# A change to a kernel

A Trainium2 kernel in raw Bass. Each change is traced through the code before it is run; then its result is given, and at the end why.

## The inputs

From the reference program:

~~~python
kernel_name = 'mk_gnn_ffn_d2_gnn_r8_5d7cdc'
~~~

The reference program's inputs, by name, type and shape:

~~~text
x: float32 [1250, 1024]
src: int32 [21250]
dst: int32 [21250]
L0_gnn_W_self0: float32 [1024, 1024]
L0_gnn_W_neigh0: float32 [1024, 1024]
L0_gnn_b0: float32 [1024]
L0_gnn_W_self1: float32 [1024, 1024]
L0_gnn_W_neigh1: float32 [1024, 1024]
L0_gnn_b1: float32 [1024]
L0_ffn_G1_R: float32 [1, 32, 4, 32]
L0_ffn_G2_R: float32 [4, 16, 1, 16]
L0_ffn_G1_I: float32 [1, 32, 4, 32]
L0_ffn_G2_I: float32 [4, 16, 1, 16]
L0_ffn_bias_real: float32 [512]
L0_ffn_bias_imag: float32 [512]
L1_gnn_W: float32 [1024, 1024]
L1_gnn_a: float32 [1, 2048]
L1_ffn_norm_weight: float32 [1024]
L1_ffn_router_weight: float32 [8, 1024]
L1_ffn_gate_up_weight: float32 [8, 704, 1024]
L1_ffn_down_weight: float32 [8, 1024, 352]
L1_ffn_residual_alpha: float32 []
~~~

## The kernel

This version passes the check below. Parts that the changes do not touch are left out, as marked.

~~~python
import numpy as np
import concourse.bass as bass
from concourse import mybir
from contextlib import ExitStack
F32 = mybir.dt.float32
F32R = mybir.dt.float32r
ALU = mybir.AluOpType
ACT = mybir.ActivationFunctionType
AX = mybir.AxisListType
N, P, D = 1250, 125, 1024
T, K, H = N // P, D // 128, D // 2
BASE = 16512
W_BYTES = K * D * 4
DG = D + 2
G_BYTES = -(-T * DG * 4 // 32) * 32
RAW_AT = 0
WH_AT = RAW_AT + W_BYTES
WL_AT = WH_AT + W_BYTES
GH_AT = WL_AT + W_BYTES
GL_AT = GH_AT + G_BYTES
LOCAL_AT = GL_AT + G_BYTES
# ... lines 22 to 27 stand in the diff
    def __call__(self, name, shape, dt=F32):
        size = 2 if dt == mybir.dt.float16 else 4
        for s in shape[1:]:
            size *= s
        t = self.nc.alloc_sbuf_tensor_at(f"{self.name}_{name}", shape, dt, offset=BASE + self.at)
        self.at += -(-size // 32) * 32
        return t
class Consts:
    SLOTS = 4
    def __init__(self, nc):
        place = Map(nc, CONST_AT, "const")
        self.ident = place("ident", [128, 128])
        self.square = place("square", [128, 128], mybir.dt.int32)
        self.power, self.eps = place("power", [P, 1]), place("eps", [P, 1])
        self.dinv = place("dinv", [P, T])
        self.raw = Map(nc, RAW_AT, "const")("raw", [128, self.SLOTS, D])
        self.raw_loaded = [nc.alloc_semaphore(f"const_raw_loaded{i}") for i in range(self.SLOTS)]
    def load_slice(self, eng, w, n):
        slot = n % self.SLOTS
        rows = w[n % K * 128:(n % K + 1) * 128, :]
# ... lines 48 to 50 left out
LANDED = 32
def move_rows(eng, to, rows, landed):
    for part in (slice(0, 112), slice(112, P)):
        eng.dma_start(to[part], rows[part]).then_inc(landed, 16)
def load_counts(eng, counts, counts_by_src, done, t):
    move_rows(eng, counts[:, :, :].bitcast(F32), counts_by_src[bass.ds(t, 1), :, :, :].rearrange("o s k d -> (o s) k d"), done)
class Dense:
    SLOTS = Consts.SLOTS
    UNFOLDED = 3
    def __init__(self, nc, const, ctx, weights, wh, wl, gh, gl, counts, scores):
        self.nc, self.const, self.weights = nc, const, weights
        self.wh, self.wl, self.gh, self.gl, self.scores = wh, wl, gh, gl, scores
        bank = lambda s: ctx.enter_context(nc.psum_tensor(f"dense_{s}", [128, 512], F32))
        self.own = [[bank(f"own{u}{j}") for j in range(2)] for u in range(2)]
        self.agg = [[bank(f"agg{u}{j}") for j in range(2)] for u in range(2)]
        self.turned = [self.agg[0][r][:, 0:4 * P].rearrange("p (k n) -> p k n", n=P) for r in range(2)]
        local = Map(nc, RAW_AT, "dense")
        self.raw, self.raw_loaded = const.raw, const.raw_loaded
        local.at += 4 * D * self.SLOTS
        self.unfold_at = local.at
        self.bias_row = local("bias_row", [P, D])
        self.x_own = local("x_own", [P, D])
        self.mean = [local(f"mean{j}", [P, H]) for j in range(2)]
        self.y = local("y", [P, D])
        assert local.at <= WH_AT, local.at
        local = Map(nc, self.unfold_at, "dense")
        self.att_row = local("att_row", [P, 2, D])
        self.products = [local(f"products{j}", [P, 2, H]) for j in range(2)]
        assert local.at <= WH_AT, local.at
        local = Map(nc, LOCAL_AT, "dense")
        self.counts = [counts, Map(nc, local.at, "dense")("counts", [P, T, P], F32R)]
        self.xt = [local(f"xt{u}", [128, 2, K, P], F32R) for u in range(2)]
        self.x = [local(f"x{u}", [P, D]) for u in range(2)]
        self.ident = const.ident[0:P, 0:P]
        self.power, self.eps, self.dinv = const.power, const.eps, const.dinv
        self.waits = local("waits", [P, 1])
        self.stats = [local(f"stats{u}", [P, 12]) for u in range(2)]
        self.moments = [local(f"moments{u}", [P, 2]) for u in range(2)]
        self.rstd = [local(f"rstd{u}", [P, 1]) for u in range(2)]
        self.score_parts = local("score_parts", [P, 2, 2, 2])
        assert local.at <= HANDED_AT, local.at
        local = Map(nc, GL_AT, "dense_ffn")
        local.at = GL_AT + G_BYTES - 6 * 4 * D
        self.ffn_bias = local("bias_row", [P, D])
        self.biased = [local(f"biased{u}", [P, D]) for u in range(2)]
        self.xn = local("xn", [P, D])
        self.ffn_y = [local(f"y{u}", [P, D]) for u in range(2)]
# ... lines 98 to 100 left out
    def __init__(self, nc, d, name, index, before):
        sem = lambda s: nc.alloc_semaphore(f"{name}_{s}")
        self.d, self.index, self.before = d, index, before
        self.next_unfolded = index + 1 == d.UNFOLDED
        self.high, self.low, self.used = sem("w_high"), sem("w_low"), sem("w_used")
# ... lines 106 to 125 left out
    def __init__(self, nc, d, name, index, before, xt_in, counts_by_src, counts_loaded, bias, residual, out):
        sem = lambda s: nc.alloc_semaphore(f"{name}_{s}")
        self.d, self.before, self.after = d, before, None
        if before is not None:
            before.after = self
        self.xt_in, self.counts_by_src, self.counts_loaded = xt_in, counts_by_src, counts_loaded
        self.bias, self.residual, self.out = bias, residual, out
        self.w = WeightSlices(nc, d, name, index, before.w if before is not None else None)
        self.once = sem("once")
        self.xt_loaded = sem("xt_loaded")
        self.x_loaded = sem("x_loaded")
        self.own_ready = sem("own_ready")
        self.w.last_used = self.own_ready
        self.agg_ready = sem("agg_ready")
        self.mean_scaled = sem("mean_scaled")
        self.x_biased = sem("x_biased")
        self.mean_ready = sem("mean_ready")
        self.y_ready = sem("y_ready")
        self.y_stored = sem("y_stored")
# ... lines 145 to 155 left out
        def loads_of(t, first, side=None):
# ... lines 157 to 276 left out
        def neighbours(t, u, first, pair=None):
# ... lines 278 to 335 left out
class Project:
    def __init__(self, nc, d, name, index, before, rows, result, normalize=False, relu=False, xt_out=None,
                 bias=None, out=None, score_w=None, counts_ahead=None, unfold=None):
        sem = lambda s: nc.alloc_semaphore(f"{name}_{s}")
        self.d, self.before, self.after = d, before, None
        before.after = self
        self.rows, self.result, self.normalize, self.relu = rows, result, normalize, relu
        self.xt_out, self.bias, self.out, self.score_w = xt_out, bias, out, score_w
        self.counts_ahead, self.unfold = counts_ahead, unfold
        self.w = WeightSlices(nc, d, name, index, before.w)
        self.x_loaded = [sem(f"x_loaded{u}") for u in range(2)]
        self.xt_high = sem("xt_high")
        self.xt_low = sem("xt_low")
        if xt_out is not None:
            self.xt_stored = [sem(f"xt_stored{u}") for u in range(2)]
        if normalize:
            self.stats_ready = sem("stats_ready")
            self.moments_ready = sem("moments_ready")
            self.rstd_ready = sem("rstd_ready")
            self.var_eps = sem("var_eps")
            self.xn_ready = sem("xn_ready")
        self.turned_ready = sem("turned_ready")
        self.acc_ready = sem("acc_ready")
        self.w.last_used = self.acc_ready
        if result != "residual":
            self.acc_high = sem("acc_high")
            self.acc_free = sem("acc_free")
        if result != "split":
            self.extra = sem("extra")
        if result == "scores":
            self.scored = sem("scored")
            self.score_ready = sem("score_ready")
        if result == "residual":
            self.biased_ready = sem("biased_ready")
            self.y_ready = sem("y_ready")
            self.y_stored = [sem(f"y_stored{u}") for u in range(2)]
        if unfold is not None:
            self.unfold_zeroed = sem("unfold_zeroed")
            self.trains_loaded = sem("trains_loaded")
            self.unfold_step = sem("unfold_step")
            self.unfold_stored = sem("unfold_stored")
# ... lines 377 to 404 left out
    def sync(self, sp):
        def step(pair, u):
# ... lines 407 to 409 left out
        if isinstance(self.before, Aggregate):
# ... lines 411 to 415 left out
            step(0, 1)
            self.before.out_stored(sp, T - 1)
        else:
            step(0, 0)
# ... lines 420 to 425 stand in the diff
        if isinstance(self.after, Project):
# ... lines 427 to 469 left out
    def unfold_all(self, pool):
        C, B, E = 4, 32, 16
        KT, HB = H // 128, B // 2
        train1, train2, w_out = self.unfold
        local = Map(self.d.nc, self.d.unfold_at, "unfold")
        first = local("first", [128, 2, KT, C, B])
# ... lines 476 to 537 left out
    def scalar(self, act):
# ... lines 539 to 549 left out
        if self.result == "scores":
            for u in range(2):
                act.wait_ge(self.before.y_stored[u], LANDED * (T // 2))
        self.result_high(act, 0, 0)
        with act.Fori(0, T // 2 - 1) as pair:
            for u in range(2):
                self.store_y(act, pair * 2 + u, u)
# ... lines 557 to 562 stand in the diff
        self.result_high(act, T - 1, 1)
        self.store_y(act, T - 1, 1)
    def stats_of(self, dve, t, u, pair):
        d = self.d
        dve.wait_ge(self.x_loaded[u], LANDED * (pair + 1))
# ... lines 568 to 589 left out
    def turn_low(self, dve, t, u):
        d = self.d
        for r in range(2):
            dve.wait_ge(self.xt_high, 2 * t + r + 1)
            low, high = d.xt[u][:, 1, 4 * r:4 * r + 4, :], d.xt[u][:, 0, 4 * r:4 * r + 4, :].bitcast(F32)
# ... lines 595 to 599 left out
    def result_of(self, dve, t, u, pair):
        d = self.d
        for j in range(2):
# ... lines 603 to 609 left out
            else:
# ... lines 611 to 618 left out
                low = d.gl[0:P, bass.ds(t, 1), cols].rearrange("p o n -> p (o n)")
# ... lines 620 to 624 left out
    def vector(self, dve):
# ... lines 626 to 638 left out
        with dve.Fori(0, T // 2 - 1) as pair:
            for u in range(2):
                self.stats_of(dve, pair * 2 + (u + 2), u, pair + 1)
                self.apply(dve, pair * 2 + (u + 2), u)
                self.result_of(dve, pair * 2 + u, u, pair)
# ... lines 644 to 650 stand in the diff
        self.result_of(dve, T - 1, 1, T // 2 - 1)
    def turn(self, pe, t, u, pair):
# ... lines 653 to 655 left out
        else:
            pe.wait_ge(self.x_loaded[u], LANDED * (pair + 1))
# ... lines 658 to 665 left out
    def tensor(self, pe):
# ... lines 667 to 691 left out
        def products_last():
            pe.wait_ge(self.y_ready if self.result == "residual" else self.acc_free, 2 * T - 4)
            pe.wait_ge(self.xt_low, T)
            for k in range(K):
                if k == K // 2 and isinstance(self.after, Project):
                    self.after.turn(pe, 0, 0, 0)
                for j in range(2):
                    ins = slice_of(1, j, k)
                    if k == K - 1:
                        ins.then_inc(self.acc_ready, 1)
# ... lines 702 to 708 left out
        with pe.Fori(1, T // 2 - 1) as pair:
            for u in range(2):
                t = pair * 2 + u
                products(t, u, 0, False)
                self.turn(pe, t + 1, 1 - u, pair + u)
# ... lines 714 to 726 stand in the diff
        self0 = Aggregate(nc, d, "self0", 0, None, xt0, counts_by_src, counts_loaded[0], bias0, None, h0)
        self0.stored_rows, self0.stored_counts = stored_rows, stored_counts
        neigh1 = Project(nc, d, "neigh1", 1, self0, h0, "split", relu=True, xt_out=xt1,
                         counts_ahead=(counts, counts_by_src, counts_loaded[1][0]), unfold=(train1, train2, w_ffn))
# ... lines 731 to 736 stand in the diff
        def _(sp):
            for s in stages:
                s.sync(sp)
        @block.gpsimd
        def _(pool):
            for s in stages:
                s.gpsimd(pool)
        @block.scalar
        def _(act):
            for s in stages:
                s.scalar(act)
        @block.vector
        def _(dve):
            for s in stages:
                s.vector(dve)
        @block.tensor
        def _(pe):
            for s in stages:
                s.tensor(pe)
# ... lines 756 to 760 left out
STEP = 4
# ... lines 762 to 766 left out
WINDOWS = N // WINDOW
WQ = WINDOW * T
WINDOW_SLOT = [0, 1, 0, 1, 2]
def count_project_phase(nc, name, const, edges_dst_chunks, edges_src_cols, edges_dst_cols, first_w, next_w, rows, xt_out,
                        wh, wl, gh, gl, counts_by_src, counts_by_dst, counts_ahead):
    sem = lambda s: nc.alloc_semaphore(f"{name}_{s}")
    W_PARTS = 4
    ROUNDS = [(0, 4), (4, 4), (8, 2)]
    PARTS = {0: [(0, 0, 0, WINDOW)], 1: [(0, WINDOW, 0, WINDOW)], 2: [(0, 2 * WINDOW, 0, WINDOW // 2), (1, 0, WINDOW // 2, WINDOW // 2)],
             3: [(1, WINDOW // 2, 0, WINDOW)], 4: [(1, WINDOW // 2 + WINDOW, 0, WINDOW)]}
    with ExitStack() as ctx:
        ps = lambda s, shape: ctx.enter_context(nc.psum_tensor(f"{name}_{s}", shape, F32))
        local = Map(nc, RAW_AT, name)
        hot_row = local("hot_row", [128, RING, WQ], F16)
        hot_column = local("hot_column", [128, RING, P + 3], F16)
        local.at = max(local.at, RAW_AT + 4 * D * (const.SLOTS + 1))
# ... lines 783 to 785 left out
        base = local("base", [128, WINDOWS])
# ... lines 787 to 799 left out
        local = Map(nc, LOCAL_AT, name)
# ... lines 801 to 806 left out
        local = Map(nc, GH_AT, name)
# ... lines 808 to 824 left out
        first, after, last, packed = (local(s, [WINDOWS, 1]) for s in ("first", "after", "last", "packed"))
        assert local.at <= GH_AT + row_nine, local.at
        w_raw = Map(nc, GL_AT, name)("w_raw", [128, K, D])
        ident = const.ident
        counted = [ps(f"counted{b}", [128, 512]) for b in range(2)]
        acc = [ps(f"acc{j}", [128, 512]) for j in range(2)]
        turned = [ps(f"turned{r}", [128, 4, P]) for r in range(2)]
        count_turned = [ps(f"count_turned{b}", [128, 512]) for b in range(2)]
        made = sem("made")
        const_made = sem("const_made")
        consts = sem("consts")
# ... lines 836 to 855 left out
        acc_ready = sem("acc_ready")
# ... lines 857 to 870 left out
        fixed = lambda t: isinstance(t, int)
# ... lines 872 to 1265 left out
EXPERTS, TOP, HID = 8, 2, 352
BLOCK = 128
BLOCKS = (TOP * N + EXPERTS * (BLOCK - 1) + EXPERTS) // BLOCK
SLOT_BLOCKS = BLOCKS + 3
# ... lines 1270 to 1281 left out
class ExpertBuffers:
    FIRST_SIDE = 1
    def __init__(self, nc):
        place = Map(nc, RAW_AT, "expert")
        self.up_raw = place("up_raw", [128, K, 2 * HID])
        self.low_at = place.at
        place = Map(nc, SIDE_AT, "expert")
        w = place("w", [128, 2, SIDE_N], F32R)
        self.up_w = w[:, :, 0:UP_N].rearrange("p s (a k n) -> p s a k n", a=2, k=K)
        self.down_w = w[:, :, UP_N:SIDE_N].rearrange("p s (a k n) -> p s a k n", a=2, k=HK)
        assert place.at == DOWN_RAW_AT
        self.down_raw = place("down_raw", [128, HK, D])
        self.late_at = place.at
        place = Map(nc, GATHERED_AT, "expert")
        self.x = place("x", [BLOCK, 2, D])
        self.plan = place("plan", [1, PLAN], I32)
        self.index = place("index", [128, SLOT_BLOCKS], I32)
        self.row = place("row", [128, SLOT_BLOCKS], I32)
        self.share = place("share", [128, SLOT_BLOCKS])
        assert place.at <= HANDED_AT, place.at
        self.gathered = nc.alloc_semaphore("expert_gathered")
    def load_up(self, eng, gate_up_t, e, p, done):
        k0, k1 = PIECES[p][0]
        eng.dma_start(self.up_raw[:, k0:k1, :],
                      gate_up_t[bass.ds(e, 1), :, k0 * 2 * HID:k1 * 2 * HID].rearrange("o p (k n) -> (o p) k n", n=2 * HID)).then_inc(done, 16)
    def load_down(self, eng, down_t, e, d, done):
        eng.dma_start(self.down_raw[0:HROWS[d], d, :],
                      down_t[bass.ds(e, 1), d * 128:d * 128 + HROWS[d], :].rearrange("o p n -> (o p) n")).then_inc(done, 16)
    def load_piece(self, eng, gate_up_t, down_t, e, p, done):
        ups, downs = PIECES[p]
        if ups:
            self.load_up(eng, gate_up_t, e, p, done)
        for d in downs:
# ... lines 1315 to 1337 stand in the diff
        low = local("low", [P, D])
        nw_row = local("nw_row", [P, D])
        h = [local(f"h{u}", [P, D]) for u in range(2)]
        scale = local("scale", [P, 1])
# ... lines 1342 to 1348 left out
        before = local("before", [P, T, E])
# ... lines 1350 to 1363 left out
        first = local("first", [P, E + 1])
# ... lines 1365 to 1374 left out
        weight_one = local("weight_one", [P, T])
# ... lines 1376 to 1382 stand in the diff
        filled16 = local("filled16", [P, T * TOP, 2, SLOT_BLOCKS], F16)
        assert local.at <= al_at, local.at
# ... lines 1385 to 1391 stand in the diff
        small = lambda s: [local(f"{s}{u}", [P, 1]) for u in range(2)]
# ... lines 1393 to 1395 left out
        both, base_scale, mean_part, base_bias = small("both"), small("base_scale"), small("mean_part"), small("base_bias")
# ... lines 1397 to 1402 left out
        acc = [[ps(f"acc{u}{b}", [128, 512]) for b in range(3)] for u in range(2)]
        turned_banks = [ps(f"turned{r}", [128, 512]) for r in range(2)]
        turned = [bank[:, 0:4 * P].rearrange("p (k n) -> p k n", n=P) for bank in turned_banks]
        logit_ps = turned_banks[1][0:P, 4 * P:4 * P + EXPERTS]
        place_ps = [acc[0][b] for b in range(2)]
# ... lines 1408 to 1418 stand in the diff
        weight_ready = sem("weight_ready")
        ph_ready = sem("ph_ready")
        pl_ready = sem("pl_ready")
        acc_ready = sem("acc_ready")
# ... lines 1423 to 1461 left out
        def tiles(eng, step):
            for t in range(3):
                step(t, t % 2, t // 2)
            with eng.Fori(0, (T - 6) // 2) as i:
                step(i * 2 + 3, 1, i + 1)
                step(i * 2 + 4, 0, i + 2)
            for t in range(T - 3, T):
                step(t, t % 2, t // 2)
# ... lines 1470 to 1475 stand in the diff
            sp.dma_start(nw_row[:, :], norm_w.broadcast_to([P, D])).then_inc(once, 16)
            sp.dma_start(router[:, :, :], router_t.rearrange("p (k e) -> p k e", e=EXPERTS)).then_inc(once, 16)
            sp.dma_start(scale[:, :], alpha.broadcast_to([P, 1])).then_inc(once, 16)
            def load_counts(t, u):
                move_rows(sp, counts[u][:, :, :], counts_by_dst[bass.ds(t, 1), :, :, :].rearrange("o d k s -> (o d) k s"), counts_loaded[u])
            def load_x(t, u):
                move_rows(sp, x[u][:, :], node_rows(rows, t), x_loaded[u])
            def store_token(t, u):
# ... lines 1484 to 1491 stand in the diff
                    sp.wait_ge(weight_ready, t + 2)
                    load_counts(t + 3, 1 - u)
                if not (fixed(t) and t == 0):
                    finish(t - 1, 1 - u, q + u - 1)
            def finish(t, u, q):
                store_token(t, u)
                sp.wait_ge(base_ready, t + 1)
                move_rows(sp, node_rows(base, t), x[u][:, :], base_stored[u])
# ... lines 1500 to 1507 stand in the diff
            tiles(sp, step)
            sp.wait_ge(acc_ready, 3 * T)
            for d, p in enumerate((2, 3, 3)):
                buffers.load_down(sp, down_t, 0, d, raw_loaded[p])
            finish(T - 1, 1, T // 2 - 1)
            for u in range(2):
                sp.wait_ge(token_stored[u], LANDED * (T // 2))
                sp.wait_ge(base_stored[u], LANDED * (T // 2))
            sp.wait_ge(buffers.gathered, 32)
        @block.gpsimd
        def _(pool):
            pool.iota(square[:, :], pattern=[[1, P]], base=0, channel_multiplier=-1).then_inc(made, 1)
            for tile, value in ((power, -0.5), (eps, 1e-5), (eps_rms, 1e-6), (one, 1.0), (zero, 0.0)):
                pool.memset(tile[:, :], value).then_inc(made, 1)
            for c, sign in enumerate((1.0, -1.0)):
                pool.memset(eps_two[:, c:c + 1], sign * 1e-5).then_inc(made, 1)
# ... lines 1524 to 1534 stand in the diff
                def then(ins):
# ... lines 1536 to 1551 left out
                pool.tensor_tensor(both[u][:, :], rstd[u][:, :], rrms[u][:, :], ALU.mult).then_inc(both_ready, 1)
                then(pool.tensor_tensor(base_scale[u][:, :], rstd[u][:, :], one[:, :], ALU.add))
                then(pool.tensor_tensor(mean_part[u][:, :], mean, rstd[u][:, :], ALU.mult))
                pool.tensor_tensor(base_bias[u][:, :], zero[:, :], mean_part[u][:, :], ALU.subtract).then_inc(bias_ready, 1)
                if fixed(t) and t == T - 3:
                    route_numbers()
            def route_numbers():
                for tile, pattern, start, by_partition in (
                        (expert_i[:, :], [[1, E]], 0, 0), (node_i[:, :], [[P, T]], 0, 1), (steps_i[:, :], [[BLOCK, T]], 0, 0),
                        (ahead_i[:, :, :], [[1, E + 1], [-1, E]], 0, 0), (place_no_i[:, :], [[1, 128]], 0, 0),
                        (block_no_i[:, :], [[1, SLOT_BLOCKS]], 0, 0), (spare_i[:, :], [[0, 1]], N, 1),
                        (less_spare_i[:, :], [[0, 1]], -N, -1), (block_i[:, :, :], [[1, BLOCKS], [0, E]], 0, 0),
# ... lines 1564 to 1571 stand in the diff
            pool.wait_ge(index_made, 1)
            pool.tensor_tensor(zero[:, :], mean_part[0][:, :], mean_part[0][:, :], ALU.subtract)
            for side in range(2):
                pool.indirect_dma_start(buffers.x[:, side, :], None, tokens,
# ... lines 1576 to 1585 stand in the diff
            def edge_high(t, u):
                act.wait_ge(weight_ready, t + 1)
                if not (fixed(t) and t < 2):
                    act.wait_ge(acc_ready, 3 * t - 3)
                act.activation(ph[u][:, :, :], weight[:, :, :], ACT.Copy).then_inc(ph_ready, 1)
# ... lines 1591 to 1604 left out
            def make_base(t, u):
                act.wait_ge(bias_ready, t + 1)
                act.activation(x[u][:, :], x[u][:, :], ACT.Identity, bias=base_bias[u][:, 0:1],
                               scale=base_scale[u][:, 0:1]).then_inc(base_ready, 1)
# ... lines 1609 to 1619 left out
            def step(t, u, q):
# ... lines 1621 to 1630 left out
                if ahead:
                    edge_exp(t + 2)
                evict(t, u, 2)
                act.wait_ge(acc_free, 3 * t + 3)
# ... lines 1635 to 1643 stand in the diff
                if ups:
                    ins = act.activation(buffers.up_w[:, side, 0, slice(*ups), :], buffers.up_raw[:, slice(*ups), :], ACT.Copy)
                for d in downs:
                    ins = act.activation(buffers.down_w[:, side, 0, d, :], buffers.down_raw[:, d, :], ACT.Copy)
                ins.then_inc(w_high, 1)
            def widen(n, rows):
                act.wait_ge(at_ready, n)
                act.activation(at32[:, rows, :], at16[:, rows, :], ACT.Copy).then_inc(at32_ready, 1)
# ... lines 1652 to 1664 left out
            act.activation(ratio[:, :], behind[:, :], ACT.Exp).then_inc(ratio_ready, 1)
            widen(1, slice(0, SETTLED * TOP))
            act.wait_ge(filled_ready, 1)
            act.activation(filled16[:, :, 0, :], filled[:, :, :], ACT.Copy).then_inc(filled16_ready, 1)
            widen(2, slice(SETTLED * TOP, T * TOP))
# ... lines 1670 to 1685 stand in the diff
                dve.wait_ge(ph_ready, t + 1)
                dve.tensor_tensor(pl[u][:, :, :], weight[:, :, :], ph[u][:, :, :].bitcast(F32), ALU.subtract).then_inc(pl_ready, 1)
            def step(t, u, q):
# ... lines 1689 to 1691 left out
                dve.wait_ge(acc_ready, 3 * t + 1)
                dve.tensor_tensor(total[u][:, :], acc[u][2][0:P, width(2):THIRD], eps_two[:, :], ALU.add).then_inc(total_ready, 1)
# ... lines 1694 to 1709 left out
                if not (fixed(t) and t < 2):
                    dve.wait_ge(token_stored[u], LANDED * q)
                    dve.wait_ge(turned_ready, t - 1)
                dve.scalar_tensor_tensor(token[u][:, :], x[u][:, :], moments[u][:, 0:1], nw_row[:, :],
                                         ALU.subtract, ALU.mult).then_inc(centred_ready, 1)
                if ahead:
# ... lines 1716 to 1725 stand in the diff
                ins.then_inc(route_step, 1)
                if wait:
# ... lines 1728 to 1746 left out
            def chosen(t0, t1):
# ... lines 1748 to 1753 left out
                S = [P, (t1 - t0) * TOP, E]
# ... lines 1755 to 1760 left out
            def rank_in_expert(t0, t1, ps):
                some = slice(t0 * TOP, t1 * TOP)
                nt = t1 - t0
                S = [P, nt, TOP, E]
# ... lines 1765 to 1768 left out
                S = [P, nt * TOP, T - 1]
# ... lines 1770 to 1773 left out
                S = [P, nt * TOP, 128]
# ... lines 1775 to 1802 left out
            S = [P, E, T]
# ... lines 1804 to 1806 left out
            S = [P, E + 1, E]
# ... lines 1808 to 1811 left out
            S = [P, T * TOP, E]
# ... lines 1813 to 1816 left out
            S = [P, T * TOP, SLOT_BLOCKS]
# ... lines 1818 to 1836 left out
            dve.tensor_tensor(filled_share[:, :, :], filled[:, :, :],
                              shares[:, :, :].rearrange("p t j -> p (t j)").unsqueeze(2).broadcast_to(S), ALU.mult).then_inc(filled_share_ready, 1)
# ... lines 1839 to 1841 left out
            then(dve.tensor_copy(buffers.row[:, 1:], row_f[:, 1:]), False)
            for p in range(len(PIECES)):
                low_half(p)
            dve.wait_ge(shared, 1)
# ... lines 1846 to 1868 stand in the diff
                ins.then_inc(acc_ready, 1)
            def turn(t, u):
                pe.wait_ge(token_ready, t + 1)
# ... lines 1872 to 1878 stand in the diff
                for k in range(K):
                    ins = pe.matmul(logit_ps, token_t[:, k, :], router[:, k, :], start=k == 0, stop=k == K - 1)
# ... lines 1881 to 1886 stand in the diff
                third(t, u, 2)
                if not (fixed(t) and t < 2):
                    route(t - 2)
            tiles(pe, step)
            def ranks(t0, t1, ps):
                n = (t1 - t0) * E
                rows = lambda tile: tile[:, t0:t1, :].rearrange("p t e -> p (t e)")
                pe.matmul(ps[0:P, 0:n], below[:, :], rows(picked), start=True, stop=False)
                pe.matmul(ps[0:P, 0:n], ones[:, :], rows(before), start=False, stop=True).then_inc(placed, 1)
# ... lines 1896 to 1919 left out
def expert_phase(nc, name, const, buffers, tokens, gate_up_t, down_t, out):
    sem = lambda s: nc.alloc_semaphore(f"{name}_{s}")
    E, KU, W2 = EXPERTS, K, 2 * HID
    with ExitStack() as ctx:
        ps = lambda s, shape: ctx.enter_context(nc.psum_tensor(f"{name}_{s}", shape, F32))
        up_w, down_w, up_raw, down_raw, plan = buffers.up_w, buffers.down_w, buffers.up_raw, buffers.down_raw, buffers.plan
        index, x, ident = buffers.index, buffers.x, const.ident
        local = Map(nc, buffers.low_at, name)
# ... lines 1928 to 1930 left out
        local = Map(nc, buffers.late_at, name)
# ... lines 1932 to 1942 left out
        turned = [ps(f"turned{r}", [128, 4, BLOCK]) for r in range(2)]
        ht_ps = ps("ht_ps", [128, HK, BLOCK])
        made = sem("made")
# ... lines 1946 to 1964 left out
        row_ready = sem("row_ready")
# ... lines 1966 to 2121 left out
        def _(pe):
# ... lines 2123 to 2134 left out
            def up(i):
# ... lines 2136 to 2140 left out
                for out, c0, done in ((gate_ps, 0, gate_done), (up_ps, HID, up_done)):
                    for k in range(K):
                        high, low = (up_w[:, bass.ds(side, 1), part, k, c0:c0 + HID].rearrange("p o n -> p (o n)") for part in range(2))
# ... lines 2144 to 2147 left out
            def down(i):
# ... lines 2149 to 2151 left out
                for j in range(2):
                    for k in range(HK):
                        high, low = (down_w[:, bass.ds(side, 1), part, k, j * H:(j + 1) * H].rearrange("p o n -> p (o n)") for part in range(2))
# ... lines 2155 to 2173 left out
def gnn_ffn_gnn_moe_kernel(nc, x, edges_src_cols, edges_dst_cols, edges_dst_chunks, w_self0, w_neigh0, bias0,
                           w_self1, w_neigh1, bias1, train1, train2, ffn_bias, att_w, att_a, norm_w, router_t,
                           gate_up_t, down_t, alpha, out):
    dram = lambda name, shape, dt=F32: nc.dram_tensor(name, shape, dt, kind="Internal").ap()
    counts_by_src = dram("counts_by_src", [T, P, T, P])
    counts_by_dst = dram("counts_by_dst", [T, P, T, P])
    w_ffn = dram("w_ffn", [D, D])
    xt0 = dram("xt0", [T, 128, 2, K, P])
    xt1 = dram("xt1", [T, 128, 2, K, P])
    h0 = dram("h0", [N, D])
    x1 = dram("x1", [N, D])
    x2 = dram("x2", [N, D])
    tokens = dram("tokens", [N, D])
    place = lambda name, shape, dt, at: nc.alloc_sbuf_tensor_at(name, shape, dt, offset=BASE + at)
    wh = place("wh", [128, K, D], F32R, WH_AT)
    wl = place("wl", [128, K, D], F32R, WL_AT)
    gh = place("gh", [128, T, DG], F32R, GH_AT)
    gl = place("gl", [128, T, DG], F32R, GL_AT)
# ... lines 2192 to 2197 stand in the diff
    before = nc.snapshot_sems()
    const = Consts(nc)
# ... lines 2200 to 2211 stand in the diff
          "w_self1", "w_neigh1", "bias1", "train1", "train2", "ffn_bias", "att_w", "att_a", "norm_w", "router_t",
          "gate_up_t", "down_t", "alpha"]
def _layout(inputs):
# ... lines 2215 to 2222 left out
    return dict(
# ... lines 2224 to 2230 left out
        router_t=a["L1_ffn_router_weight"].reshape(EXPERTS, K, 128).transpose(2, 1, 0).reshape(128, K * EXPERTS),
        gate_up_t=a["L1_ffn_gate_up_weight"].reshape(EXPERTS, 2 * HID, K, 128).transpose(0, 3, 2, 1).reshape(EXPERTS, 128, K * 2 * HID),
        down_t=a["L1_ffn_down_weight"].transpose(0, 2, 1),
        alpha=a["L1_ffn_residual_alpha"].reshape(1, 1))
# ... lines 2235 to 2249 left out
~~~

## The check

Each version is built for the chip and then run in the instruction-level simulator with its race detector on. The run must end, and the outputs must be finite and agree with the reference within bounds. A version can fail by a data race, a semaphore race, a deadlock, NaN or inf, wrong values, a read of memory that it has not written, or a refusal by the build. The simulator fills memory that was never written with NaN and refuses most reads of bytes that still belong to an earlier tile. The race detector takes semaphore waits and drains, with what follows from them, as order. Queue order serves between TensorE's matmuls and transposes, except in the row-tile case below; on another engine it does not order a compute instruction's write after an earlier compute instruction's read, whatever the distance. It also counts as data races, when nothing orders them, two engines on one PSUM bank and 32-partition quadrant, reads included; two matmuls from different row tiles of one tiling mode into one bank and quadrant; and two Pool instructions in which different Q7 cores both read or both write the same 16 partitions, the cores being counted from each operand's start partition. A wait on an engine's compute instruction covers its earlier compute instructions. Most reads of SBUF or PSUM bytes last written under another tensor's name are refused, padding included.

## Change 1, to the kernel above

~~~diff
--- before.py
+++ after.py
@@ -22,6 +22,28 @@
 SBUF_END = 229344
 CONST_AT = SBUF_END - BASE - 1152
 HANDED_AT = CONST_AT - 5024
+EDGE_BYTES = -(-T * P * 4 // 32) * 32
+FIRST_ROWS_AT = HANDED_AT + 96
+FIRST_K = T - 2
+LARGEST = 3.4028234e38
+class FirstEdges:
+    def __init__(self, nc):
+        local = Map(nc, RAW_AT, "first")
+        self.counts = local("counts", [P, T, P])
+        self.ph = local("ph", [P, T, P], F32R)
+        self.in_place = Map(nc, local.at, "first")("values", [P, T, P])
+        self.pl = local("pl", [P, T, P], F32R)
+        self.at = local.at
+        assert local.at <= RAW_AT + 4 * D * Consts.SLOTS
+        self.rows = Map(nc, FIRST_ROWS_AT, "first")("rows", [P, 2, P])
+        sem = lambda s: nc.alloc_semaphore(f"first_{s}")
+        self.counts_loaded = sem("counts_loaded")
+        self.rows_made = sem("rows_made")
+        self.leaky_ready, self.e_ready = sem("leaky_ready"), sem("e_ready")
+        self.weight_ready, self.ph_ready = sem("weight_ready"), sem("ph_ready")
+        self.step = sem("step")
+    def values(self, ks):
+        return self.in_place[:, ks, :]
 class Map:
     def __init__(self, nc, at, name):
         self.nc, self.at, self.name = nc, at, name
@@ -420,6 +442,10 @@
             step(0, 1)
         if self.counts_ahead is not None:
             load_counts(sp, *self.counts_ahead, 0)
+        if self.result == "scores":
+            sp.wait_ge(self.w.low, K)
+            move_rows(sp, self.first_edges.counts[:, :, :], self.counts_by_dst[0:1, :, :, :].rearrange("o d k s -> (o d) k s"),
+                      self.first_edges.counts_loaded)
         with sp.Fori(1, T // 2 - 1) as pair:
             for u in range(2):
                 step(pair, u)
@@ -557,6 +583,13 @@
                 self.turn_high(act, pair * 2 + (u + 2), u, pair + 1)
                 self.result_high(act, pair * 2 + (u + 1), 1 - u)
         self.store_y(act, T - 2, 0)
+        if self.result == "scores":
+            first, ks = self.first_edges, slice(0, FIRST_K)
+            act.wait_ge(first.leaky_ready, 1)
+            act.activation(first.values(ks), first.values(ks), ACT.Exp, scale=-1.0).then_inc(first.e_ready, 1)
+            act.activation(first.rows[:, :, :], d.agg[1][0][0:P, 0:2 * P].rearrange("p (t n) -> p t n", n=P), ACT.Copy)
+            act.wait_ge(first.weight_ready, 1)
+            act.activation(first.ph[:, ks, :], first.values(ks), ACT.Copy).then_inc(first.ph_ready, 1)
         if self.after is None:
             self.scalar_tail(act)
     def scalar_tail(self, act):
@@ -644,7 +677,21 @@
                 self.turn_low(dve, pair * 2 + (u + 2), u)
         if isinstance(self.after, Project):
             self.after.prepare_first(dve)
+        if self.result == "scores":
+            first, ks, S = self.first_edges, slice(0, FIRST_K), [P, FIRST_K, P]
+            dve.wait_ge(first.rows_made, 1)
+            dve.wait_ge(self.score_ready, FIRST_K)
+            dve.tensor_tensor(first.values(ks), self.d.agg[1][0][0:P, 0:P].unsqueeze(1).broadcast_to(S),
+                              self.d.scores[:, ks, 1:2].broadcast_to(S), ALU.add).then_inc(first.step, 1)
+            dve.wait_ge(first.step, 1)
+            dve.scalar_tensor_tensor(first.values(ks), first.values(ks), 0.1, first.values(ks), ALU.mult, ALU.max).then_inc(first.leaky_ready, 1)
         self.result_of(dve, T - 2, 0, T // 2 - 1)
+        if self.result == "scores":
+            dve.wait_ge(first.counts_loaded, LANDED)
+            dve.wait_ge(first.e_ready, 1)
+            dve.scalar_tensor_tensor(first.values(ks), first.values(ks), LARGEST, first.counts[:, ks, :], ALU.min, ALU.mult).then_inc(first.weight_ready, 1)
+            dve.wait_ge(first.ph_ready, 1)
+            dve.tensor_tensor(first.pl[:, ks, :], first.values(ks), first.ph[:, ks, :].bitcast(F32), ALU.subtract).then_inc(first.step, 1)
         if self.after is None:
             self.vector_tail(dve)
     def vector_tail(self, dve):
@@ -714,13 +761,18 @@
                 products(t, u, 1, False)
         products(T - 2, 0, 0, False)
         self.turn(pe, T - 1, 1, T // 2 - 1)
+        if self.result == "scores":
+            pe.wait_ge(self.score_ready, 2)
+            for t in range(2):
+                ins = pe.matmul(d.agg[1][0][0:P, t * P:(t + 1) * P], d.scores[:, t, 0:1].broadcast_to([P, P]), d.ident, start=True, stop=True)
+            ins.then_inc(self.first_edges.rows_made, 1)
         products(T - 2, 0, 1, False)
         if self.after is not None:
             products_last()
         else:
             products(T - 1, 1, 0, False)
             products(T - 1, 1, 1, False)
-def dense_phase(nc, const, wh, wl, gh, gl, counts, scores, counts_loaded, xt0, xt1, counts_by_src, stored_rows, stored_counts, x, h0, x1, x2,
+def dense_phase(nc, const, first_edges, counts_by_dst, wh, wl, gh, gl, counts, scores, counts_loaded, xt0, xt1, counts_by_src, stored_rows, stored_counts, x, h0, x1, x2,
                 w_self0, w_neigh1, w_self1, w_ffn, att_w, bias0, bias1, train1, train2, ffn_bias, att_a):
     with ExitStack() as ctx:
         d = Dense(nc, const, ctx, [w_self0, w_neigh1, w_self1, w_ffn, att_w], wh, wl, gh, gl, counts, scores)
@@ -731,6 +783,7 @@
         self1 = Aggregate(nc, d, "self1", 2, neigh1, xt1, counts_by_src, counts_loaded[1], bias1, x, x1)
         ffn = Project(nc, d, "ffn", 3, self1, x1, "residual", normalize=True, bias=ffn_bias, out=x2)
         att_h = Project(nc, d, "att_h", 4, ffn, x2, "scores", normalize=True, score_w=att_a)
+        att_h.first_edges, att_h.counts_by_dst = first_edges, counts_by_dst
         stages = (self0, neigh1, self1, ffn, att_h)
         block = ctx.enter_context(nc.Block())
         @block.sync
@@ -1315,23 +1368,23 @@
             self.load_down(eng, down_t, e, d, done)
 PIECES = [((0, 3), ()), ((3, 6), ()), ((6, 8), (0,)), (None, (1, 2))]
 PIECE_LOADS = [1, 1, 2, 2]
-def attention_phase(nc, name, const, buffers, rows, counts_by_dst, scores, norm_w, router_t, gh, gl, base, tokens, alpha, gate_up_t, down_t):
+def attention_phase(nc, name, const, first_edges, buffers, rows, counts_by_dst, scores, norm_w, router_t, gh, gl, base, tokens, alpha, gate_up_t, down_t):
     sem = lambda s: nc.alloc_semaphore(f"{name}_{s}")
     E = EXPERTS
-    LARGEST = 3.4028234e38
     THIRD = DG // 3
     BANKS = [2, 0, 1]
     width = lambda b: THIRD if b < 2 else D - 2 * THIRD
     with ExitStack() as ctx:
         ps = lambda s, shape: ctx.enter_context(nc.psum_tensor(f"{name}_{s}", shape, F32))
-        local = Map(nc, RAW_AT, name)
-        counts = [local(f"counts{u}", [P, T, P]) for u in range(2)]
-        z = [local(f"z{u}", [P, T, P]) for u in range(2)]
+        local = Map(nc, first_edges.at, name)
+        counts = [first_edges.counts, local("counts1", [P, T, P])]
+        z0 = local("z0", [P, T, P])
+        map_at = local.at
+        z = [z0, local("z1", [P, T, P])]
         e = local("e", [P, T, P])
         weight = local("weight", [P, T, P])
-        ph_at = local.at
-        ph = [local(f"ph{u}", [P, T, P], F32R) for u in range(2)]
-        pl = [local(f"pl{u}", [P, T, P], F32R) for u in range(2)]
+        ph = [first_edges.ph, local("ph1", [P, T, P], F32R)]
+        pl = [first_edges.pl, local("pl1", [P, T, P], F32R)]
         al_at = local.at
         al_row = local("al_row", [P, T, P])
         x = [local(f"x{u}", [P, D]) for u in range(2)]
@@ -1376,7 +1429,8 @@
         shares = local("shares", [P, T, TOP])
         row_f = local("row_f", [128, SLOT_BLOCKS])
         assert local.at <= GH_AT, local.at
-        local = Map(nc, ph_at, f"{name}_map")
+        assert map_at >= RAW_AT + 4 * K * 2 * HID
+        local = Map(nc, map_at, f"{name}_map")
         at32 = local("at32", [P, T * TOP, 128])
         filled = local("filled", [P, T * TOP, SLOT_BLOCKS])
         filled_share = local("filled_share", [P, T * TOP, SLOT_BLOCKS])
@@ -1385,7 +1439,7 @@
         local = Map(nc, LOCAL_AT, name)
         token = [local(f"token{u}", [P, D]) for u in range(2)]
         token_t = local("token_t", [128, K, P])
-        ident = local("ident", [P, P])
+        ident = const.ident[0:P, 0:P]
         square = local("square", [P, P], mybir.dt.int32)
         router = local("router", [128, K, EXPERTS])
         sc = scores
@@ -1408,11 +1462,11 @@
         count_ps, index_ps, share_ps = acc[0][2], acc[1][0], acc[1][1]
         once = sem("once")
         made = sem("made")
-        consts = sem("consts")
         row_ready = sem("row_ready")
         al_ready = sem("al_ready")
         counts_loaded = [sem(f"counts_loaded{u}") for u in range(2)]
         x_loaded = [sem(f"x_loaded{u}") for u in range(2)]
+        late_z = sem("late_z")
         z_ready = sem("z_ready")
         leaky_ready = sem("leaky_ready")
         e_ready = sem("e_ready")
@@ -1470,6 +1524,7 @@
         fixed = lambda t: isinstance(t, int)
         side = buffers.FIRST_SIDE
         SETTLED = T - 2
+        LATE = slice(FIRST_K, T)
         block = ctx.enter_context(nc.Block())
         @block.sync
         def _(sp):
@@ -1484,8 +1539,9 @@
                 sp.wait_ge(token_ready, t + 1)
                 move_rows(sp, node_rows(tokens, t), token[u][:, :], token_stored[u])
             def step(t, u, q):
-                if fixed(t) and t == T - 2:
+                if fixed(t) and t == T - 1:
                     sp.wait_ge(weight_ready, T)
+                    sp.wait_ge(acc_ready, 3 * T - 3)
                     for p in range(3):
                         buffers.load_up(sp, gate_up_t, 0, p, raw_loaded[p])
                 if not fixed(t) or t + 3 < T:
@@ -1500,8 +1556,8 @@
                 if not fixed(t) or t + 2 < T:
                     sp.wait_ge(base_stored[u], LANDED * q + LANDED)
                     load_x(t + 2, u)
+            load_counts(1, 1)
             for t in range(2):
-                load_counts(t, t)
                 load_x(t, t)
             sp.wait_ge(weight_ready, 1)
             load_counts(2, 0)
@@ -1524,11 +1580,11 @@
                 pool.memset(gh[0:P, :, D + c:D + c + 1].bitcast(F32), sign).then_inc(made, 1)
             pool.memset(gl[0:P, :, D:DG].bitcast(F32), 0.0).then_inc(made, 1)
             pool.wait_ge(made, 11)
-            pool.wait_ge(al_ready, 3)
             def edge_z(t, u):
                 if not (fixed(t) and t < 2):
                     pool.wait_ge(leaky_ready, t - 1)
-                pool.tensor_tensor(z[u][:, :, :], al_row[:, bass.ds(t, 1), :].broadcast_to([P, T, P]),
+                rows = first_edges.rows[:, 1:2, :] if fixed(t) and t == 1 else al_row[:, bass.ds(t, 1), :]
+                pool.tensor_tensor(z[u][:, :, :], rows.broadcast_to([P, T, P]),
                                    sc[:, :, 1:2].broadcast_to([P, T, P]), ALU.add).then_inc(z_ready, 1)
             def step(t, u, q):
                 done = [0]
@@ -1564,8 +1620,9 @@
                         (sign_i[:, :, :], [[0, E // 2], [-2, 2]], 1, 0)):
                     pool.iota(tile, pattern=pattern, base=start, channel_multiplier=by_partition).then_inc(route_made, 1)
                 pool.memset(ones[:, :], 1.0).then_inc(route_made, 1)
-            for t in range(3):
-                edge_z(t, t % 2)
+            edge_z(1, 1)
+            pool.wait_ge(al_ready, 2)
+            edge_z(2, 0)
             tiles(pool, step)
             for u in range(2):
                 pool.wait_ge(token_stored[u], LANDED * (T // 2))
@@ -1576,10 +1633,6 @@
                                         bass.IndirectOffsetOnAxis(buffers.index[:, side:side + 1], 0)).then_inc(buffers.gathered, 16)
         @block.scalar
         def _(act):
-            act.wait_ge(row_ready, 1)
-            for r, (k0, kn) in enumerate([(0, 4), (4, 4), (8, 2)]):
-                act.activation(al_row[:, k0:k0 + kn, :],
-                               acc[r // 2][r % 2][0:P, 0:kn * P].rearrange("p (k n) -> p k n", n=P), ACT.Copy).then_inc(al_ready, 1)
             def edge_exp(t):
                 act.wait_ge(leaky_ready, t + 1)
                 act.activation(e[:, :, :], e[:, :, :], ACT.Exp, scale=-1.0).then_inc(e_ready, 1)
@@ -1635,9 +1688,16 @@
                 act.activation(low[:, :], low[:, :], ACT.Exp, scale=-1.0).then_inc(exp_ready, 1)
                 if ahead:
                     edge_high(t + 2, u)
-            for t in range(2):
-                edge_exp(t)
-                edge_high(t, t)
+            act.wait_ge(leaky_ready, 1)
+            act.activation(first_edges.values(LATE), first_edges.values(LATE), ACT.Exp, scale=-1.0).then_inc(e_ready, 1)
+            act.wait_ge(weight_ready, 1)
+            act.activation(ph[0][:, LATE, :], first_edges.values(LATE), ACT.Copy).then_inc(ph_ready, 1)
+            act.wait_ge(row_ready, 1)
+            for r in range(2):
+                act.activation(al_row[:, 2 + 4 * r:6 + 4 * r, :],
+                               acc[1][r][0:P, 0:4 * P].rearrange("p (k n) -> p k n", n=P), ACT.Copy).then_inc(al_ready, 1)
+            edge_exp(1)
+            edge_high(1, 1)
             def high_half(p):
                 ups, downs = PIECES[p]
                 act.wait_ge(raw_loaded[p], 16 * PIECE_LOADS[p])
@@ -1670,16 +1730,13 @@
             high_half(3)
         @block.vector
         def _(dve):
-            dve.wait_ge(made, 1)
-            dve.tensor_scalar(ident[:, :], square[:, :], 0.0, None, ALU.is_equal).then_inc(consts, 1)
-            dve.wait_ge(made, 11)
             def edge_leaky(t, u):
-                dve.wait_ge(z_ready, t + 1)
+                dve.wait_ge(z_ready, t)
                 dve.wait_ge(weight_ready, t)
                 dve.scalar_tensor_tensor(e[:, :, :], z[u][:, :, :], 0.1, z[u][:, :, :], ALU.mult, ALU.max).then_inc(leaky_ready, 1)
             def edge_weight(t, u, q):
                 dve.wait_ge(e_ready, t + 1)
-                dve.wait_ge(counts_loaded[u], LANDED * q + LANDED)
+                dve.wait_ge(counts_loaded[u], LANDED * q + LANDED * u)
                 dve.wait_ge(pl_ready, t)
                 dve.scalar_tensor_tensor(weight[:, :, :], e[:, :, :], LARGEST, counts[u][:, :, :], ALU.min, ALU.mult).then_inc(weight_ready, 1)
             def edge_low(t, u):
@@ -1716,10 +1773,19 @@
                     edge_low(t + 2, u)
                 if fixed(t) and t == T - 2:
                     route_setup()
-            for t in range(2):
-                edge_leaky(t, t)
-                edge_weight(t, t, 0)
-                edge_low(t, t)
+            S = [P, T - FIRST_K, P]
+            late = first_edges.values(LATE)
+            dve.tensor_tensor(late, first_edges.rows[:, 0:1, :].broadcast_to(S), sc[:, LATE, 1:2].broadcast_to(S), ALU.add).then_inc(late_z, 1)
+            dve.wait_ge(late_z, 1)
+            dve.scalar_tensor_tensor(late, late, 0.1, late, ALU.mult, ALU.max).then_inc(leaky_ready, 1)
+            dve.wait_ge(e_ready, 1)
+            dve.scalar_tensor_tensor(late, late, LARGEST, counts[0][:, LATE, :], ALU.min, ALU.mult).then_inc(weight_ready, 1)
+            dve.wait_ge(ph_ready, 1)
+            dve.tensor_tensor(pl[0][:, LATE, :], late, ph[0][:, LATE, :].bitcast(F32), ALU.subtract).then_inc(pl_ready, 1)
+            edge_leaky(1, 1)
+            edge_weight(1, 1, 0)
+            edge_low(1, 1)
+            dve.wait_ge(made, 11)
             n = [0]
             def then(ins, wait=True):
                 n[0] += 1
@@ -1846,23 +1912,25 @@
             then(dve.tensor_copy(buffers.share[:, 1:], share_ps[:, 0:last]), False)
         @block.tensor
         def _(pe):
-            pe.wait_ge(consts, 1)
-            for t in range(T):
-                r = t // 4
-                ins = pe.matmul(acc[r // 2][r % 2][0:P, (t % 4) * P:(t % 4 + 1) * P],
-                                sc[:, t, 0:1].broadcast_to([P, P]), ident[:, :], start=True, stop=True)
-            ins.then_inc(row_ready, 1)
-            pe.wait_ge(al_ready, 3)
             pe.wait_ge(made, 11)
+            def score_rows():
+                for t in range(2, T):
+                    r, k = (t - 2) // 4, (t - 2) % 4
+                    ins = pe.matmul(acc[1][r][0:P, k * P:(k + 1) * P], sc[:, t, 0:1].broadcast_to([P, P]), ident, start=True, stop=True)
+                ins.then_inc(row_ready, 1)
             def third(t, u, n):
-                if n == 0:
+                if n == 0 and not (fixed(t) and t == 0):
                     pe.wait_ge(pl_ready, t + 1)
+                if n == 0 and fixed(t) and t == 1:
+                    pe.wait_ge(al_ready, 2)
                 if not (fixed(t) and t < 2):
                     pe.wait_ge(acc_free, 3 * t + n - 5)
                 b = BANKS[n]
                 cols = slice(b * THIRD, (b + 1) * THIRD)
                 out = acc[u][b][0:P, 0:THIRD]
                 for k in range(T):
+                    if fixed(t) and t == 0 and n == 0 and k == FIRST_K:
+                        pe.wait_ge(pl_ready, 1)
                     pe.matmul(out, ph[u][:, k, :], gh[0:P, k, cols], start=k == 0, stop=False)
                     pe.matmul(out, ph[u][:, k, :], gl[0:P, k, cols], start=False, stop=False)
                     ins = pe.matmul(out, pl[u][:, k, :], gh[0:P, k, cols], start=False, stop=k == T - 1)
@@ -1872,7 +1940,7 @@
                 pe.wait_ge(token_t_ready, t)
                 pe.wait_ge(logit_read, t)
                 for k in range(K):
-                    ins = pe.transpose(turned[k // 4][:, k % 4, :], token[u][:, k * 128:(k + 1) * 128], ident[:, :])
+                    ins = pe.transpose(turned[k // 4][:, k % 4, :], token[u][:, k * 128:(k + 1) * 128], ident)
                 ins.then_inc(turned_ready, 1)
             def route(t):
                 pe.wait_ge(token_t_ready, t + 1)
@@ -1881,6 +1949,8 @@
                 ins.then_inc(logit_ready, 1)
             def step(t, u, q):
                 third(t, u, 0)
+                if fixed(t) and t == 0:
+                    score_rows()
                 if not (fixed(t) and t < 2):
                     turn(t - 2, u)
                 third(t, u, 1)
@@ -2192,6 +2262,7 @@
     counts = place("counts", [P, T, P], F32R, HANDED_AT)
     scores = place("scores", [P, T, 2], F32, HANDED_AT)
     counts_loaded = [[nc.alloc_semaphore(f"counts_loaded{i}{u}") for u in range(2)] for i in range(2)]
+    first_edges = FirstEdges(nc)
     def clear_semaphores(before):
         nc.clear_and_free_semaphores(nc.allocated_since(before))
         nc.all_engine_barrier()
@@ -2200,12 +2271,12 @@
     stored_rows, stored_counts = count_project_phase(
         nc, "neigh0", const, edges_dst_chunks, edges_src_cols, edges_dst_cols, w_neigh0, w_self0, x, xt0, wh, wl, gh, gl,
         counts_by_src, counts_by_dst, (counts, counts_by_src, counts_loaded[0][0]))
-    dense_phase(nc, const, wh, wl, gh, gl, counts, scores, counts_loaded, xt0, xt1, counts_by_src, stored_rows, stored_counts, x, h0, x1, x2,
+    dense_phase(nc, const, first_edges, counts_by_dst, wh, wl, gh, gl, counts, scores, counts_loaded, xt0, xt1, counts_by_src, stored_rows, stored_counts, x, h0, x1, x2,
                 w_self0, w_neigh1, w_self1, w_ffn, att_w, bias0, bias1, train1, train2, ffn_bias, att_a)
     clear_semaphores(before)
     experts = ExpertBuffers(nc)
     before = nc.snapshot_sems()
-    attention_phase(nc, "att", const, experts, x2, counts_by_dst, scores, norm_w, router_t, gh, gl, out, tokens, alpha, gate_up_t, down_t)
+    attention_phase(nc, "att", const, first_edges, experts, x2, counts_by_dst, scores, norm_w, router_t, gh, gl, out, tokens, alpha, gate_up_t, down_t)
     clear_semaphores(before)
     expert_phase(nc, "experts", const, experts, tokens, gate_up_t, down_t, out)
 _NAMES = ["x", "edges_src_cols", "edges_dst_cols", "edges_dst_chunks", "w_self0", "w_neigh0", "bias0",
~~~

### Trace

1. Hunks in order.
- `FirstEdges`: counts, ph, values/pl at RAW_AT, rows at HANDED_AT+96, seven semaphores.
- `sync`: early counts load for the scores stage.
- `scalar` and `vector`: edge weights of tile 0, k 0..7.
- `tensor`: two score rows into `agg[1][0]`.
- `dense_phase`: signature and attributes.
- Attention buffers: slot 0 of counts/ph/pl shared, map region moved to `map_at`, `ident` from const, `consts` removed, `late_z` added.
- SP: up-weight loads moved to step T-1, counts for tile 0 no longer loaded.
- Pool: `edge_z(1)`, `edge_z(2)` only. ACT: late part and al_row copies. DVE: late part, z_ready and counts_loaded thresholds. PE: `score_rows`, waits in `third`. Kernel: `FirstEdges` created before the snapshot.

2. Space. [P,10,125] fp32 is 5000 bytes, padded to 5024. Three make 15072, against 16384 for four raw slots. Attention then adds counts1, z0, z1, e, weight, ph1, pl1: 15072 + 7*5024 = 50240, the old `al_at`. Rows: scores take 96 bytes padded, rows 1024, ending at HANDED_AT+1120 below CONST_AT. `map_at` = 25120, and up_raw needs 4*8*704 = 22528, so the assert holds. SLOT_BLOCKS is 27+3 = 30; map size is 10240+3*2400 = 17440, ending at 42560 < 50240.

3. Does the early counts DMA hit raw slots still being read? It follows `sp.wait_ge(self.w.low, K)`. A low half is made from raw and the high half, so all eight slices are consumed. The lines making the halves are left out. PE needs all of them for its first tile, before any loop trip, so tiles 0 and 1, loaded already, should suffice to satisfy this wait.

4. Does DVE's write of `values` over raw slots 2 and 3 race its own earlier reads? Queue order is no help for DVE. It waits on `rows_made`, which PE raises after products that consumed the low halves; that is a real chain.

5. PSUM in att_h. PE writes `agg[1][0]` columns 0:250. `turned` uses `agg[0]`, products presumably `own` (left out). DVE reads the bank and increments `first.step`, waits for it, then raises `leaky_ready`; ACT reads only after `leaky_ready`. The two readers never share the bank in time. The tensor_tensor has one PSUM input, as the Trainium skill's page "PSUM — Partial Sum Buffer" demands. Each row is a lone start/stop matmul, so clearing written-bits does not lose the other row's data.

6. Can the new waits lock att_h? DVE needs score_ready 8 after loop results 0..7; PE needs 2. DVE raises leaky without ACT's new block, then `result_of(8)`, whose ACT part is already issued. ACT exp then releases `e_ready`, DVE weight, ACT ph, DVE pl. PE's tile 9 products need acc_free 16, tiles 0..7. No cycle, provided score_ready counts one per tile; its increments are left out.

7. Names in values/pl. DVE writes `first_values`, ACT exponentiates it in place, DVE multiplies it. The final subtract reads values and writes `first_pl` on the same elements in the same order. Slice k 0..7 is thereafter read only as pl. Slices 8 and 9 are written as values in attention first, then as pl after `ph_ready`. No crossed name.

8. Is counts_by_dst landed when SP reads it in the dense phase? The stores' waits, through `stored_counts` or the end of the count phase, are in left-out lines. The verdict cannot use a fault there. Nine tiles in three dense stages precede the read; time alone is not order, so this stays an open risk.

9. Attention start. DVE late: rows[:,0] plus sc, `late_z`, leaky 1. ACT exp gives e_ready 1; weight_ready 1; ph_ready 1; pl_ready 1. ACT's row copy in att_h had no increment, but its later ph increment covers it, and DVE waited for that; the block's end stands before Pool reads rows[:,1].

10. Counters. `edge_z(1)` gives z_ready 1, `edge_leaky(1)` waits z_ready 1 and makes leaky 2. Tile 2: z0 fresh, leaky wait 1, z_ready 2. Tile 3: leaky wait 2 protects z1. Tile 9: leaky wait 8, tile 7 done, and z_ready 9. Counts: tile 1 waits 32 on slot 1; tile 2 (q=1,u=0) waits 32, its first load here; tile 3 waits 64; tile 8 waits 128, loads 2,4,6,8. All consistent. Load of tile 2 follows weight_ready 1, the last read of counts0.

11. PE. `third(0,0)` reads k 0..7 made in the former block, and stops for pl_ready 1 at k=8. Then score_rows writes `acc[1][0]` and `acc[1][1]`, 500 columns each, tiles 2..9. ACT copies them to al_row 2:6 and 6:10, al_ready 2. Does tile 1 collide? `third(1,0)` waits al_ready 2 before any acc[1] bank. Tile 0 uses acc[0]. ACT waits row_ready only after having released ph_ready 1, so PE can get there.

12. Reuse of ph0. `edge_high(2,0)` waits acc_ready 3, tile 0 finished. edge_low(2) follows it through ph_ready 3.

13. Up-weight loads over 0..22528: counts0, ph0, pl0, counts1, part of z0. weight_ready 10 ends the counts and z0 reads; acc_ready 27 ends PE reads of ph0/pl0 for tile 8. Is 27 reachable? PE's step 8 includes turn(6), needing token 6, whose slot was freed by the store of tile 4 in SP step 5. finish(7) was in step 8. Reachable without step 9.

14. Map region now lies on z1, e, weight, part of ph1. at32 (25120..35360) is written by ACT after weight_ready 10, which ends reads of z1 and e. filled (35360..) overlays weight, read last for tile 9's pl; routing tile 9 comes after PE consumed that. filled16 reaches ph1 only up to 42560, after `filled_ready`, hence after tile 9's sums.

15. Removed waits. `consts` served the local ident; const.ident outlives phases. DVE's made 11 moved behind edge work that uses no Pool-made constant; made still totals 1+5+2+2+1 = 11.

16. Weighing. No printed line yields a fault. Riskiest access is the up-weight DMA over ph0/pl0, closed by `sp.wait_ge(acc_ready, 3 * T - 3)`. Remaining doubt is in left-out lines: landing of counts_by_dst and the use of `agg[1][0]`. A pass is forecast.

Verdict before the run: it passes the check (chance of passing: 80 in 100).

### Result

The version passed the check.

## Why change 1 passed

A near version failed with a data race:

~~~text
PsumBankConflict: PSUM bank conflict (core 0): Activation READ(dense_agg10) and the earlier DVE READ(dense_agg10) both use PSUM bank 6, partitions 0-31, and nothing orders them: the earlier instruction is DVE instruction #930 and engine Activation is only synchronized with DVE instructions through #916.
Prior Instruction I-6551 : DVE TensorTensor wait:S[att_h_score_ready]>=8 out=[dt.float32@first_values_57_set:[[1250, 125], [1, 1000]]] in=[dt.float32@dense_agg10_set:[[512, 125], [0, 8], [1, 125]], dt.float32@scores_54_set+1:[[20, 125], [2, 8], [0, 125]]] op=AluOpType.add  update:S[first_step]++1
[cut]
~~~

From that version to this one:

~~~diff
--- before.py
+++ after.py
@@ -586,8 +586,7 @@
         if self.result == "scores":
             first, ks = self.first_edges, slice(0, FIRST_K)
-            act.wait_ge(first.rows_made, 1)
-            act.activation(first.rows[:, :, :], d.agg[1][0][0:P, 0:2 * P].rearrange("p (t n) -> p t n", n=P), ACT.Copy)
             act.wait_ge(first.leaky_ready, 1)
             act.activation(first.values(ks), first.values(ks), ACT.Exp, scale=-1.0).then_inc(first.e_ready, 1)
+            act.activation(first.rows[:, :, :], d.agg[1][0][0:P, 0:2 * P].rearrange("p (t n) -> p t n", n=P), ACT.Copy)
             act.wait_ge(first.weight_ready, 1)
             act.activation(first.ph[:, ks, :], first.values(ks), ACT.Copy).then_inc(first.ph_ready, 1)
~~~

The place most easily broken is PSUM bank `agg[1][0]`. PE writes two score rows there. DVE then reads it for `first.values`, and ACT reads it to fill `first.rows`.

The near version let ACT copy after `act.wait_ge(first.rows_made, 1)`. That orders ACT behind PE only. The message names ACT's read of `dense_agg10` and DVE instruction #930, the `TensorTensor` that updates `first_step`, with ACT synchronized with DVE only through #916.

Here the copy comes after `act.wait_ge(first.leaky_ready, 1)`. DVE raises `leaky_ready` on an instruction issued after `dve.wait_ge(first.step, 1)`, so its bank read has completed. PE's writes are ordered too, because DVE had waited for `rows_made`. The added exp between touches only SBUF.

The deciding rule is in the stated check and in the Trainium skill's page "PSUM — Partial Sum Buffer": two engines may not be on one bank and quadrant at once, reads against reads included. The page measures such reads as an error with mostly wrong data on trn2. A chip run of either version is not run.

The trace in hindsight. The forecast was right. Step 5 decided it, with the right chain through `first.step` and `leaky_ready`.

Step 8 is false in "Nine tiles in three dense stages precede the read": four stages precede `att_h`, of ten tiles each. Step 6's "PE's tile 9 products need acc_free 16" is not shown by the printed code: the printed wait of that value, `2 * T - 4`, stands in `products_last`, which `att_h` skips because its `after` is `None`; the wait it uses is left out.

Step 14 misses that at32, ending at 35360, also covers the first 192 bytes of weight, which starts at 35168.

Steps 3, 5, 6, 8 and 14 leaned partly on left-out lines. The pass settles, for the simulator, the landing of `counts_by_dst`, the other uses of `agg[1][0]`, and the map overlay.

To carry over. When a change lets two engines read one freshly written PSUM bank, check for a wait between the two readers as well as each reader's wait on the writer.
